# A change to a kernel

A Trainium2 kernel in raw Bass. Each change is traced through the code before it is run; then its result is given, and at the end why.

## The inputs

From the reference program:

~~~python
kernel_name = 'mk_early_fusion_embed_d2_tok_img768_r4_28ceae'
~~~

The reference program's inputs, by name, type and shape:

~~~text
x: float32 [32, 3, 96, 96]
x_txt: int32 [32, 128]
mask_BS_i2_0: int32 [32, 128]
L0_tok_W_repr: float32 [5, 3]
L0_tok_b_repr: float32 [5]
L0_tok_W_proj: float32 [5, 192, 256]
L0_tok_b_proj: float32 [5, 192]
L0_txt_token_table: float32 [8000, 192]
L0_txt_segm_table: float32 [3, 192]
L0_attn_Wqkv: float32 [576, 192]
L0_attn_Wproj: float32 [192, 192]
L0_attn_Wv: float32 [16, 256]
L0_attn_bv: float32 [16]
L0_ffn_gate_weight: float32 [8, 192]
L0_ffn_w1: float32 [8, 192, 768]
L0_ffn_b1: float32 [8, 768]
L0_ffn_w2: float32 [8, 768, 192]
L0_ffn_b2: float32 [8, 192]
L1_attn_Wq: float32 [192, 192]
L1_attn_bq: float32 [192]
L1_attn_Wk: float32 [192, 192]
L1_attn_bk: float32 [192]
L1_attn_Wv: float32 [192, 192]
L1_attn_bv: float32 [192]
L1_attn_Wo: float32 [192, 192]
L1_attn_bo: float32 [192]
L1_attn_rel_emb: float32 [65, 16]
L1_ffn_gate_w: float32 [8, 192]
L1_ffn_gate_b: float32 [8]
L1_ffn_W1: float32 [8, 192, 192]
L1_ffn_B1: float32 [8, 192]
L1_ffn_W3: float32 [8, 192, 192]
L1_ffn_B3: float32 [8, 192]
L1_ffn_W2: float32 [8, 96, 192]
L1_ffn_B2: float32 [8, 192]
L1_ffn_Ws1: float32 [192, 192]
L1_ffn_Bs1: float32 [192]
L1_ffn_Ws3: float32 [192, 192]
L1_ffn_Bs3: float32 [192]
L1_ffn_Ws2: float32 [96, 192]
L1_ffn_Bs2: float32 [192]
~~~

## The kernel

This version passes the check below. Parts that the changes do not touch are left out, as marked.

~~~python
from contextlib import ExitStack
import numpy as np
import concourse.bass as bass
from concourse import mybir
F32 = mybir.dt.float32
I32 = mybir.dt.int32
BF16 = mybir.dt.bfloat16
ALU = mybir.AluOpType
ACT = mybir.ActivationFunctionType
AX = mybir.AxisListType.X
B = 32
NI = 36
NT = 128
T = NI + NT
S = B * T
# ... lines 16 to 18 left out
NH = 12
HG = NH // G
HS = D // NH
# ... lines 22 to 25 left out
TOWN = (80, 84)
# ... lines 27 to 31 left out
def pipelined(eng, first, second, third, beside):
    def around(b, p, with_third, with_first):
        def place(at):
            for kind, part in beside.get(at, ()):
                if kind == "third" and with_third:
                    third[part](b, p)
                if kind == "first" and with_first:
                    first[part](b + 2, p)
        second(b + 1, 1 - p, place)
    for part in first:
        part(0, 0)
    around(-1, 1, False, True)
    for p in range(2):
        around(p, p, True, True)
    with eng.Fori(1, B // 2 - 1) as pair:
        for p in range(2):
            around(pair * 2 + p, p, True, True)
    around(B - 2, 0, True, False)
    for part in third:
        part(B - 1, 1)
# ... lines 52 to 59 left out
def rows_of(h, b, j, n):
    return h[bass.ds(b * T + T0[j], n), :]
@stage
def build_attention0(nc, h_in, h_out, v0_rows, c):
    with ExitStack() as ctx:
# ... lines 65 to 91 left out
        v0x = [sb(f"v0x{p}", [128, NH, T]) for p in range(2)]
# ... lines 93 to 101 left out
        lg = sb("lg", [TR, 2 * NH, NC])
        lmax = sb("lmax", [TR, 2 * NH])
        lsum = sb("lsum", [TR, 2 * NH])
        rsum = sb("rsum", [TR, 2 * NH])
        ex = sb("ex", [TR, 2 * NH, NC])
        att = [sb(f"att{p}", [TR, 2 * NH, NC]) for p in range(2)]
        att_t = sb("att_t", [NG, G, T])
        vd_t = sb("vd_t", [NG, G, GF])
        tail_part = sb("tail_part", [GF, G, T])
        ct = sb("ct", [GF, G, T])
        hres = sb("hres", [TR, 2, D])
        hnew = sb("hnew", [TR, 2, D])
        p_x = ps("p_x", [128, 512])
        p_q = ps("p_q", [128, 2, 512])
        p_e = ps("p_e", [128, 3, 512])
        p_v = ps("p_v", [128, 512])
        p_a = ps("p_a", [128, 512])
        p_xt = p_x[0:GF, 0:G * T].rearrange("p (g t) -> p g t", g=G)
        p_vd = p_x[0:NG, 0:G * GF].rearrange("p (g f) -> p g f", g=G)
        p_vt = p_v[0:GF, 0:G * T].rearrange("p (g t) -> p g t", g=G)
        p_at = p_a[0:NG, 0:G * T].rearrange("p (g t) -> p g t", g=G)
        p_o = p_a[0:TR, 0:2 * D].rearrange("p (j f) -> p j f", j=2)
        p_c = p_q[0:GF, 0, 0:G * T].rearrange("p (g t) -> p g t", g=G)
        p_w = p_q[0:GF, 1, 0:G * T].rearrange("p (g t) -> p g t", g=G)
        const_in = sem("const_in")
        cleared = sem("cleared")
        h_in_sem = sem("h_in")
        hres_in = sem("hres_in")
        h_stored = sem("h_stored")
        aggr_in = sem("aggr_in")
        aggr = sem("aggr")
        rstd_ready = sem("rstd_ready")
        pool0 = sem("pool0")
        xn_ready = sem("xn_ready")
        xt_done = sem("xt_done")
        xt_copied = sem("xt_copied")
        qkv_done = sem("qkv_done")
        qkv_copied = sem("qkv_copied")
        spread_done = sem("spread_done")
        v0_stored = sem("v0_stored")
        v0_spread = sem("v0_spread")
        outer_ready = sem("outer_ready")
        bilin_done = sem("bilin_done")
        vt_copied = sem("vt_copied")
        k_summed = sem("k_summed")
        v_summed = sem("v_summed")
        soft = sem("soft")
        ktail_ready = sem("ktail_ready")
        vtail_ready = sem("vtail_ready")
        kdiag_ready = sem("kdiag_ready")
        qk_ready = sem("qk_ready")
        logits_done = sem("logits_done")
        lg_shifted = sem("lg_shifted")
        exp_done = sem("exp_done")
        att_ready = sem("att_ready")
        vdiag_ready = sem("vdiag_ready")
        turned = sem("turned")
        turned_copied = sem("turned_copied")
        ctx_done = sem("ctx_done")
        vec2 = sem("vec2")
        ct_ready = sem("ct_ready")
        proj_done = sem("proj_done")
        hnew_ready = sem("hnew_ready")
        consts = [(ident[:], c["ident"]), (wqkv[:], c["wqkv"]), (wproj[:], c["wproj"]),
                  (spread[:], c["spread"]), (bv[:], c["bv"]), (reset[:], c["reset"]),
                  (head_mask[:], c["head_mask"]), (tail_rows[:], c["tail_rows"]), (set_mask[:], c["set_mask"]),
                  (wv_pad[:, :, 5 * HS:6 * HS], c["wv"])]
        block = ctx.enter_context(nc.Block())
        @block.sync
        def _(sp):
            sp.wait_ge(cleared, 4)
            for dst, src in consts:
                sp.dma_start(dst, src).then_inc(const_in, 16)
            def first(b, p):
                wait_reuse(sp, xn_ready, b)
                for j in range(2):
                    sp.dma_start(hb[:, j, :], rows_of(h_in, b, j, TR)).then_inc(h_in_sem, 16)
            def second(b, p, place):
                place(0)
            def residual(b, p):
# ... lines 182 to 191 stand in the diff
                for g in range(G):
                    sp.dma_start(v0_rows[g * GF:(g + 1) * GF, :], qkv[p][:, 2 * G + g, :]).then_inc(v0_stored, 16)
                wait_reuse(sp, outer_ready, NH * (b - 1))
                sp.wait_ge(v0_stored, 32 * b + 32)
# ... lines 196 to 204 stand in the diff
            nc.gpsimd.memset(kdiag[:], 0.0).then_inc(cleared, 1)
            nc.gpsimd.memset(vdiag[0][:], 0.0).then_inc(cleared, 1)
            nc.gpsimd.memset(vdiag[1][:], 0.0).then_inc(cleared, 1)
            nc.gpsimd.memset(half[:], -0.5).then_inc(cleared, 1)
            nc.gpsimd.memset(eps[:], EPS).then_inc(cleared, 1)
            pool.wait_ge(cleared, 6)
            def first(b, p):
                pool.wait_ge(aggr, 2 * b + 2)
                nc.gpsimd.tensor_tensor(var_eps[:], mean_var[:, :, 1], eps[:], ALU.add).then_inc(pool0, 1)
                pool.wait_ge(pool0, b + 1)
                nc.gpsimd.tensor_tensor(rstd[:], var_eps[:], half[:], ALU.pow).then_inc(rstd_ready, 1)
            def second(b, p, place):
                pool.wait_ge(ktail_ready, 2 * b + 2)
                wait_reuse(pool, logits_done, b)
                nc.gpsimd.tensor_tensor(qk_tail[:], qkv[p][:, 0:2, :], ktail[:], ALU.mult).then_inc(qk_ready, 1)
                place(0)
            pipelined(pool, [first], second, [], {0: [("first", 0)]})
        @block.vector
        def _(dve):
            dve.wait_ge(const_in, 16 * len(consts))
            dve.wait_ge(cleared, 6)
            def first(b, p):
                dve.wait_ge(h_in_sem, 32 * b + 32)
                for j in range(2):
                    nc.vector.bn_stats(stats[:, j, :], hb[:, j, :]).then_inc(aggr_in, 1)
                dve.wait_ge(aggr_in, 2 * b + 2)
                nc.vector.tensor_copy(carrier[:], half[:, 0:1])
                for j in range(2):
                    nc.vector.bn_aggr(mean_var[:, j, :], stats[:, j, :]).then_inc(aggr, 1)
            def normalise(b, p):
                dve.wait_ge(rstd_ready, b + 1)
                wait_reuse(dve, xt_done, b)
                for j in range(2):
                    i = nc.vector.tensor_scalar(xn[:, j, :], hb[:, j, :], mean_var[:, j, 0:1], rstd[:, j:j + 1],
                                                ALU.subtract, ALU.mult)
                i.then_inc(xn_ready, 1)
            def sums(b, src, tail, scanned, sets, summed, diag):
                for g in range(G):
                    nc.vector.tensor_tensor_scan(tail[:, g, :], reset[:], src[:, g, :], 0.0, ALU.mult, ALU.add
                                                 ).then_inc(scanned, 1)
                dve.wait_ge(scanned, 2 * b + 2)
                nc.vector.tensor_copy(sets[:, :, 0:10], tail[:, :, 15:160:16]).then_inc(summed, 1)
                dve.wait_ge(summed, 4 * b + 1)
                nc.vector.tensor_tensor(sets[:, :, 10:15], sets[:, :, 0:10:2], sets[:, :, 1:10:2], ALU.add
                                        ).then_inc(summed, 1)
                dve.wait_ge(summed, 4 * b + 2)
                nc.vector.tensor_tensor(sets[:, :, 15:17], sets[:, :, 10:14:2], sets[:, :, 11:14:2], ALU.add
                                        ).then_inc(summed, 1)
                dve.wait_ge(summed, 4 * b + 3)
                nc.vector.tensor_tensor(sets[:, :, 17:18], sets[:, :, 15:16], sets[:, :, 16:17], ALU.add
                                        ).then_inc(summed, 1)
                dve.wait_ge(summed, 4 * b + 4)
                return [nc.vector.tensor_tensor(diag[:, g, :, 0:NS],
                                                sets[:, g:g + 1, :].broadcast_to([GF, HG, NS]),
                                                head_mask[:].unsqueeze(2).broadcast_to([GF, HG, NS]), ALU.mult)
                        for g in range(G)][-1]
            def k_sums(b, p):
                dve.wait_ge(qkv_copied, 2 * b + 2)
                wait_reuse(dve, logits_done, b)
                wait_reuse(dve, qk_ready, b)
                sums(b, qkv[p][:, 2:4, :], ktail, ktail_ready, ksets, k_summed, kdiag).then_inc(kdiag_ready, 1)
            def v_sums(b, p):
                dve.wait_ge(vt_copied, b + 1)
                sums(b, vt, vtail[p], vtail_ready, vsets, v_summed, vdiag[p]).then_inc(vdiag_ready, 1)
            def products(b, p, h):
                dve.wait_ge(spread_done, NH * b + h + 1)
                wait_reuse(dve, bilin_done, NH * b + h - 2)
                nc.vector.tensor_tensor(outer[h % 3][:], p_e[:, h % 3, 0:2 * T].rearrange("p (a t) -> p a t", a=2),
                                        v0x[p][:, h, :].unsqueeze(1).broadcast_to([128, 2, T]), ALU.mult
# ... lines 274 to 280 stand in the diff
                for j in range(2):
                    nc.vector.scalar_tensor_tensor(
                        lg[:, j * NH:(j + 1) * NH, :],
                        p_a[0:TR, j * 228:(j + 1) * 228].rearrange("p (h s) -> p h s", h=NH), SCALE,
                        set_mask[:, j:j + 1, :].broadcast_to([TR, NH, NC]), ALU.mult, ALU.add).then_inc(soft, 1)
                dve.wait_ge(soft, 5 * b + 2)
                nc.vector.tensor_reduce(lmax[:], lg[:], AX, ALU.max).then_inc(soft, 1)
# ... lines 288 to 308 stand in the diff
                dve.wait_ge(ctx_done, b + 1)
                nc.vector.tensor_tensor(tail_part[:], p_w, vtail[p][:], ALU.mult).then_inc(vec2, 1)
                dve.wait_ge(vec2, b + 1)
                nc.vector.tensor_tensor(ct[:], tail_part[:], p_c, ALU.add).then_inc(ct_ready, 1)
            def residual(b, p):
                dve.wait_ge(proj_done, b + 1)
                dve.wait_ge(hres_in, 32 * b + 32)
# ... lines 316 to 322 stand in the diff
            def copy_xt(b, p):
                act.wait_ge(xt_done, b + 1)
                nc.scalar.copy(xt[:], p_xt).then_inc(xt_copied, 1)
            def copy_qkv(i):
                def part(b, p):
                    act.wait_ge(qkv_done, 2 * b + i + 1)
                    nc.scalar.copy(qkv[p][:, 3 * i:3 * i + 3, :],
                                   p_q[0:GF, i, 0:3 * T].rearrange("p (o t) -> p o t", o=3)).then_inc(qkv_copied, 1)
                return part
            def second(b, p, place):
                for h in range(7):
                    place(h)
                act.wait_ge(lg_shifted, b + 1)
                wait_reuse(act, att_ready, b)
                nc.scalar.activation(ex[:], lg[:], ACT.Exp).then_inc(exp_done, 1)
                for h in range(7, NH):
                    place(h)
                act.wait_ge(bilin_done, NH * b + NH)
                wait_reuse(act, vdiag_ready, b)
                nc.scalar.activation(vt[:], p_vt, ACT.Identity, bias=bv[:]).then_inc(vt_copied, 1)
            def copy_turned(b, p):
# ... lines 344 to 351 stand in the diff
            pe.wait_ge(cleared, 6)
            def first(b, p):
                pe.wait_ge(xn_ready, b + 1)
                wait_reuse(pe, turned_copied, 2 * b - 2)
                wait_reuse(pe, xt_copied, b)
                for g in range(G):
                    for j in range(2):
                        mm = nc.tensor.transpose(p_xt[:, g, T0[j]:T0[j] + TR], xn[:, j, g * GF:(g + 1) * GF],
                                                 ident[0:TR, 0:TR])
                mm.then_inc(xt_done, 1)
            def project_in(b, p):
                pe.wait_ge(xt_copied, b + 1)
                wait_reuse(pe, ct_ready, b - 1)
                wait_reuse(pe, qkv_copied, 2 * b)
                for i in range(2):
                    for o in range(3):
                        for k in range(G):
                            mm = nc.tensor.matmul(p_q[0:GF, i, o * T:(o + 1) * T],
                                                  wqkv[:, k, (3 * i + o) * GF:(3 * i + o + 1) * GF], xt[:, k, :],
                                                  start=(k == 0), stop=(k == G - 1))
                    mm.then_inc(qkv_done, 1)
            def heads_out(b, p, h):
                g, hh = h // HG, h % HG
                wait_reuse(pe, outer_ready, NH * b + h - 2)
                for a in range(2):
                    mm = nc.tensor.matmul(p_e[:, h % 3, a * T:(a + 1) * T], spread[:, hh, a, :], qkv[p][:, 2 + g, :],
                                          start=True, stop=True)
                mm.then_inc(spread_done, 1)
            def contract(b, h):
                g, hh = h // HG, h % HG
                pe.wait_ge(outer_ready, NH * b + h + 1)
                if h == 0:
                    wait_reuse(pe, vt_copied, b)
                for a in range(2):
                    mm = nc.tensor.matmul(p_vt[:, g, :], wv_pad[:, a, (5 - hh) * HS:(11 - hh) * HS],
                                          outer[h % 3][:, a, :], start=(hh == 0 and a == 0),
                                          stop=(hh == HG - 1 and a == 1))
                mm.then_inc(bilin_done, 1)
            def logits(b, p):
                pe.wait_ge(kdiag_ready, b + 1)
                pe.wait_ge(qk_ready, b + 1)
                wait_reuse(pe, turned_copied, 2 * b)
                wait_reuse(pe, hnew_ready, b - 1)
                for j in range(2):
                    for g in range(G):
                        at = j * 228 + g * NG
                        nc.tensor.matmul(p_a[0:TR, at:at + NG], qkv[p][:, g, T0[j]:T0[j] + TR],
                                         kdiag[:, g, :, :].rearrange("p h s -> p (h s)"), start=True, stop=False)
                        mm = nc.tensor.matmul(p_a[0:TR, at + NS:at + NG:NC], qk_tail[:, g, T0[j]:T0[j] + TR],
                                              head_mask[:], start=False, stop=True)
                mm.then_inc(logits_done, 1)
            def second(b, p, place):
                pe.wait_ge(qkv_copied, 2 * b + 2)
                if isinstance(b, int) and b == 0:
                    heads_out(b, p, 0)
                    heads_out(b, p, 1)
                for h in range(NH):
                    if h + 2 < NH:
                        heads_out(b, p, h + 2)
                    elif not (isinstance(b, int) and b == B - 1):
                        pe.wait_ge(qkv_copied, 2 * b + 4)
                        heads_out(b + 1, 1 - p, h + 2 - NH)
                    if h == 3:
                        logits(b, p)
                    contract(b, h)
                    place(h)
            def turn(b, p):
                pe.wait_ge(att_ready, b + 1)
                pe.wait_ge(vdiag_ready, b + 1)
                pe.wait_ge(xt_copied, b + 2 if not isinstance(b, int) else min(b + 2, B))
                wait_reuse(pe, hnew_ready, b)
                for g in range(G):
                    nc.tensor.transpose(p_vd[:, g, :], vdiag[p][:, g, :, :].rearrange("p h s -> p (h s)"),
                                        ident[0:GF, 0:GF])
                    for j in range(2):
                        mm = nc.tensor.transpose(
                            p_at[:, g, T0[j]:T0[j] + TR],
                            att[p][:, j * NH + g * HG:j * NH + (g + 1) * HG, :].rearrange("p h s -> p (h s)"),
                            ident[0:TR, 0:TR])
                mm.then_inc(turned, 1)
            def context(b, p):
                pe.wait_ge(turned_copied, 2 * b + 2)
                pe.wait_ge(qkv_copied, 2 * b + 4 if not isinstance(b, int) else min(2 * b + 4, 2 * B))
                for g in range(G):
                    nc.tensor.matmul(p_c[:, g, :], vd_t[:, g, :], att_t[:, g, :], start=True, stop=True)
                    mm = nc.tensor.matmul(p_w[:, g, :], tail_rows[:], att_t[:, g, :], start=True, stop=True)
                mm.then_inc(ctx_done, 1)
            def project_out(b, p):
                pe.wait_ge(ct_ready, b + 1)
                pe.wait_ge(lg_shifted, b + 2 if not isinstance(b, int) else min(b + 2, B))
                for j in range(2):
                    for g in range(G):
                        mm = nc.tensor.matmul(p_o[:, j, :], ct[:, g, T0[j]:T0[j] + TR], wproj[:, g, :],
# ... lines 445 to 451 stand in the diff
QR = NH * QB
QG = 3
REL_W = T + (NQ - 1) * QB
V0 = (HG - 1) * HS
VW = V0 + HS + V0
@stage
def build_attention1(nc, h_in, h_out, c):
    with ExitStack() as ctx:
        def sb(name, shape):
            return ctx.enter_context(nc.sbuf_tensor("a1_" + name, shape, F32))
        def ps(name, shape):
            return ctx.enter_context(nc.psum_tensor("a1_" + name, shape, F32))
        def sem(name):
            return nc.alloc_semaphore(name="a1_" + name)
        ident = sb("ident", [128, 128])
        wqk = sb("wqk", [GF, G, 2 * D])
        wv = sb("wv", [GF, G, D])
        wo = sb("wo", [GF, G, D])
        bqk = sb("bqk", [GF, 2 * G])
        bv = sb("bv", [TR, D])
        bo = sb("bo", [TR, D])
        spread = sb("spread", [GF, HG, 128])
        query_mask = sb("query_mask", [128, TP])
        head_mask = sb("head_mask", [GF, HG])
        rel = sb("rel", [128, REL_W])
        half = sb("half", [TR, 2])
        eps = sb("eps", [TR, 2])
        carrier = sb("carrier", [TR, 1])
        hb = sb("hb", [TR, 2, D])
        stats = sb("stats", [TR, 2, 6])
        mean_var = sb("mean_var", [TR, 2, 2])
        var_eps = sb("var_eps", [TR, 2])
        rstd = sb("rstd", [TR, 2])
        xn = sb("xn", [TR, 2, D])
        xt = [sb(f"xt{p}", [GF, G, T]) for p in range(2)]
        qk = [sb(f"qk{p}", [GF, 2 * G, TP]) for p in range(2)]
        q_heads = [sb(f"q_heads{p}", [GF, G, NQ, NH, QB]) for p in range(2)]
        q_block = [sb(f"q_block{p}", [128, NQ, NH, QB]) for p in range(2)]
        v_pad = [sb(f"v_pad{p}", [TR, 2, NH, VW]) for p in range(2)]
        ntop = sb("ntop", [QR, NQ])
        ex = [sb(f"ex{i}", [QR, QG, T]) for i in range(3)]
        esum = sb("esum", [QR, NQ])
        rsum = sb("rsum", [QR, NQ])
        ex_t = [sb(f"ex_t{p}", [TR, 2, NH, TP]) for p in range(2)]
        ct = sb("ct", [GF, G, T])
        hres = sb("hres", [TR, 2, D])
        hbias = sb("hbias", [TR, 2, D])
        hnew = sb("hnew", [TR, 2, D])
        p_x = ps("p_x", [128, 512])
        p_q = ps("p_q", [128, 2, 512])
        p_s = ps("p_s", [128, 2, 512])
        p_t = ps("p_t", [128, 2, 512])
        p_c = ps("p_c", [128, 512])
        p_xt = p_x[0:GF, 0:G * T].rearrange("p (g t) -> p g t", g=G)
        p_o = p_x[0:TR, 0:2 * D].rearrange("p (j f) -> p j f", j=2)
        p_ct = p_c[0:GF, 0:G * TP].rearrange("p (g t) -> p g t", g=G)
        const_in = sem("const_in")
        cleared = sem("cleared")
        h_in_sem = sem("h_in")
        hres_in = sem("hres_in")
        h_stored = sem("h_stored")
        stats_ready = sem("stats_ready")
        aggr = sem("aggr")
        pool0 = sem("pool0")
        rstd_ready = sem("rstd_ready")
        xn_ready = sem("xn_ready")
        xt_done = sem("xt_done")
        xt_copied = sem("xt_copied")
        qk_done = sem("qk_done")
        qk_copied = sem("qk_copied")
        q_heads_ready = sem("q_heads_ready")
        spread_done = sem("spread_done")
        q_block_ready = sem("q_block_ready")
        v_done = sem("v_done")
        v_ready = sem("v_ready")
        scores_done = sem("scores_done")
        ntop_ready = sem("ntop_ready")
        exp_done = sem("exp_done")
        turned = sem("turned")
        turned_copied0 = sem("turned_copied0")
# ... lines 532 to 539 left out
        hnew_ready = sem("hnew_ready")
# ... lines 541 to 547 left out
        def _(sp):
            for dst, src in consts:
                sp.dma_start(dst, src).then_inc(const_in, 16)
            def first(b, p):
                wait_reuse(sp, xn_ready, b)
                for j in range(2):
                    sp.dma_start(hb[:, j, :], rows_of(h_in, b, j, TR)).then_inc(h_in_sem, 16)
            def second(b, p, place):
                place(0)
            def residual(b, p):
                wait_reuse(sp, hbias_ready, b)
                for j in range(2):
                    sp.dma_start(hres[:, j, :], rows_of(h_in, b, j, TR)).then_inc(hres_in, 16)
            def store(b, p):
                sp.wait_ge(hnew_ready, b + 1)
                for j in range(2):
                    sp.dma_start(rows_of(h_out, b, j, TOWN[j]), hnew[0:TOWN[j], j, :]).then_inc(h_stored, 16)
            pipelined(sp, [first], second, [residual, store],
                      {0: [("third", 0), ("first", 0), ("third", 1)]})
            sp.wait_ge(h_stored, 32 * B)
        @block.gpsimd
        def _(pool):
# ... lines 570 to 595 left out
            def second(b, p, place):
                place(0)
            def add_bias(b, p):
                pool.wait_ge(hres_in, 32 * b + 32)
                wait_reuse(pool, hnew_ready, b)
                nc.gpsimd.tensor_tensor(hbias[:], hres[:], bo[:].unsqueeze(1).broadcast_to([TR, 2, D]), ALU.add
                                        ).then_inc(hbias_ready, 1)
            pipelined(pool, [first, split_heads], second, [add_bias],
                      {0: [("third", 0), ("first", 0), ("first", 1)]})
        @block.vector
        def _(dve):
# ... lines 607 to 634 left out
            def second(b, p, place):
                dve.wait_ge(v_done, b + 1)
                wait_reuse(dve, context_done, b - 1)
                for j in range(2):
                    i = nc.vector.tensor_tensor(v_pad[p][:, j, :, V0:V0 + HS],
                                                p_o[:, j, :].rearrange("p (h e) -> p h e", h=NH),
                                                bv[:].rearrange("p (h e) -> p h e", h=NH), ALU.add)
# ... lines 642 to 651 left out
                def copy_turned(k):
# ... lines 653 to 657 left out
                for k in range(NG3 + 2):
# ... lines 659 to 667 left out
                    if k >= 2:
                        copy_turned(k - 2)
                    place(k)
            def residual(b, p):
                dve.wait_ge(proj_done, b + 1)
                dve.wait_ge(hbias_ready, b + 1)
                wait_reuse(dve, h_stored, 32 * b)
                nc.vector.tensor_tensor(hnew[:], p_o, hbias[:], ALU.add).then_inc(hnew_ready, 1)
            pipelined(dve, [first, normalise] + [block_queries(i) for i in range(4)], second, [residual],
                      {0: [("first", 0)], 2: [("first", 1)], 3: [("third", 0)], 6: [("first", 2), ("first", 3)],
                       7: [("first", 4), ("first", 5)]})
        @block.scalar
        def _(act):
# ... lines 681 to 683 left out
            def copy_xt(b, p):
# ... lines 685 to 691 left out
            def second(b, p, place):
                def copy_turned(k):
# ... lines 694 to 699 left out
                for k in range(NG3 + 2):
# ... lines 701 to 708 left out
                    if k >= 2:
                        copy_turned(k - 2)
                    place(k)
# ... lines 712 to 715 left out
            pipelined(act, [copy_xt, copy_qk], second, [copy_ct],
                      {1: [("third", 0)], 4: [("first", 0)], 5: [("first", 1)]})
        @block.tensor
        def _(pe):
            pe.wait_ge(const_in, 16 * len(consts))
            pe.wait_ge(cleared, 8)
            def first(b, p):
                pe.wait_ge(xn_ready, b + 1)
                wait_reuse(pe, hnew_ready, b - 1)
# ... lines 725 to 749 left out
            def second(b, p, place):
                wait_reuse(pe, hnew_ready, b - 1)
# ... lines 752 to 779 left out
                for k in range(NG3 + 2):
# ... lines 781 to 784 left out
                    place(k)
            def context(g):
                def part(b, p):
# ... lines 788 to 791 left out
                    for h in range(HG):
                        for j in range(2):
                            mm = nc.tensor.matmul(
                                p_ct[:, g, :], v_pad[p][0:TOWN[j], j, g * HG + h, V0 - h * HS:V0 - h * HS + GF],
                                ex_t[p][0:TOWN[j], j, g * HG + h, :], start=(h == 0 and j == 0),
# ... lines 797 to 800 left out
            def project_out(b, p):
                pe.wait_ge(ct_copied, b + 1)
                pe.wait_ge(v_ready, b + 2 if not isinstance(b, int) else min(b + 2, B))
# ... lines 804 to 808 left out
            pipelined(pe, [first, project_in] + [spread_queries(i) for i in range(4)], second,
                      [context(0), context(1), project_out],
                      {0: [("third", 0)], 1: [("third", 1)], 3: [("third", 2)], 4: [("first", 0)],
# ... lines 812 to 986 left out
        before = sb("before", [128, E0 * NTILE])
# ... lines 988 to 1143 left out
def build_dispatch(nc, pre, w2_rows, c, t, h_out, rows):
    with ExitStack() as ctx:
# ... lines 1146 to 1160 left out
        before = sb("before", [128, E, NTILE])
# ... lines 1162 to 1194 left out
        def _(sp):
# ... lines 1196 to 1198 left out
            sp.dma_start(h_out[0:S, :].rearrange("(t p) f -> p t f", p=128), t["h"][:]).then_inc(stored, 16)
# ... lines 1200 to 1202 left out
            sp.dma_start(h_out[S:S + 256, :].rearrange("(t p) f -> p t f", p=128), zeros[:, :, 0:D]
# ... lines 1204 to 1306 left out
def build_sparse0(nc, c, t, rows, h_out):
    with ExitStack() as ctx:
# ... lines 1309 to 1351 left out
        def _(pool):
# ... lines 1353 to 1371 left out
            def step(i, s):
# ... lines 1373 to 1376 left out
                for a in range(2):
                    nc.gpsimd.indirect_dma_start(h_out[:, :],
# ... lines 1379 to 1388 left out
        def _(dve):
# ... lines 1390 to 1393 left out
            def copy_xt(i, s):
                dve.wait_ge(turned, SL * i + s + 1)
                nc.vector.tensor_copy(xt[s % 2][:], p_xt).then_inc(xt_copied, 1)
            def step(i, s):
# ... lines 1398 to 1406 left out
                if nxt:
                    copy_xt(*nxt)
# ... lines 1409 to 1424 left out
            copy_xt(0, 0)
# ... lines 1426 to 1438 left out
        def _(pe):
# ... lines 1440 to 1457 left out
            def second(i, s, k):
# ... lines 1459 to 1468 left out
            def step(i, s):
                nxt = ahead(i, s, 1)
                for k in range(M0):
# ... lines 1472 to 1475 left out
                    second(i, s, k)
# ... lines 1477 to 1482 left out
def build_sparse1(nc, c, t, rows, h_out):
    with ExitStack() as ctx:
# ... lines 1485 to 1537 left out
        def _(pool):
# ... lines 1539 to 1557 left out
            def step(i, s):
# ... lines 1559 to 1562 left out
                for a in range(2):
                    nc.gpsimd.indirect_dma_start(h_out[:, :],
# ... lines 1565 to 1624 left out
        def _(act):
            def copy_xt(i, s):
                act.wait_ge(turned, SL * i + s + 1)
                nc.scalar.copy(xt[s % 2][:], p_xt).then_inc(xt_copied, 1)
            def step(i, s):
# ... lines 1630 to 1637 left out
                if nxt:
                    copy_xt(*nxt)
# ... lines 1640 to 1642 left out
            copy_xt(0, 0)
            in_rounds(act, step)
        @block.tensor
        def _(pe):
# ... lines 1647 to 1669 left out
            def second(i, s):
# ... lines 1671 to 1677 left out
            def step(i, s):
# ... lines 1679 to 1681 left out
                second(i, s)
# ... lines 1683 to 1691 left out
def build_shared(nc, c, t, h_acc, h_out):
    with ExitStack() as ctx:
# ... lines 1694 to 1730 left out
        def _(sp):
# ... lines 1732 to 1738 left out
            def store(i, n):
                sp.wait_ge(added, i + 1)
                sp.dma_start(h_out.rearrange("(t p) f -> p t f", p=128)[:, bass.ds(i * CH, n), :],
                             h[:, bass.ds(i * CH, n), :]).then_inc(stored, 16)
            over_chunks(sp, load)
            over_chunks(sp, store)
# ... lines 1745 to 1793 left out
        def _(pe):
# ... lines 1795 to 1808 left out
            def second(i, n):
# ... lines 1810 to 1817 left out
            second(0, CH)
            with pe.Fori(1, NCH - 1) as i:
                first(i + 1, CH)
                second(i, CH)
            first(NCH, NTILE - NCH * CH)
            second(NCH - 1, CH)
            second(NCH, NTILE - NCH * CH)
def build_moe(nc, layer, h_in, h_out, c):
# ... lines 1826 to 1828 left out
    h_acc = h_out if layer == 0 else nc.dram_tensor("h_acc1", (S + 256, D), F32, kind="Internal").ap()
    with ExitStack() as ctx:
# ... lines 1831 to 1846 left out
        if layer == 1:
            build_shared(nc, c, t, h_acc, h_out)
# ... lines 1849 to 1855 left out
IT = [(3 * i, min(BI, B - 3 * i)) for i in range(-(-B // BI))]
TB = 4
@stage
def build_embed(nc, h_out, c, token_table, segm_table):
    with ExitStack() as ctx:
# ... lines 1861 to 1864 left out
        pix = sb("pix", [128, KI, B * NI])
# ... lines 1866 to 1872 left out
        ids = [sb(f"ids{k}", [NT, B], I32) for k in range(2)]
        below = [sb(f"below{k}", [NT, B]) for k in range(2)]
        row = [sb(f"row{k}", [NT, B], I32) for k in range(2)]
        tok = sb("tok", [NT, B, D])
        seg = sb("seg", [NT, B, D])
# ... lines 1878 to 1888 left out
        gathered = [sem(f"gathered{i}") for i in range(B // TB)]
# ... lines 1890 to 1895 left out
        h3 = h_out.rearrange("(b t) f -> b t f", t=T)
        block = ctx.enter_context(nc.Block())
        @block.sync
        def _(sp):
# ... lines 1900 to 1912 left out
            for i in range(B // TB):
# ... lines 1914 to 1918 left out
            sp.wait_ge(text_stored, 16 * (B // TB))
        @block.gpsimd
        def _(pool):
            nc.gpsimd.memset(ones[:], 1.0).then_inc(ones_ready, 1)
            pool.wait_ge(rows_ready, 2)
            for b in range(B):
# ... lines 1925 to 1929 left out
        def _(dve):
# ... lines 1931 to 1954 left out
            for i in range(B // TB):
# ... lines 1956 to 1998 left out
def layout(x):
# ... lines 2000 to 2005 left out
    pix = x["x"].reshape(B, CIN, side, 16, side, 16).transpose(1, 3, 5, 0, 2, 4)
    c["em_pix"] = pix.reshape(KI, 128, B * NI)
# ... lines 2008 to 2088 left out
def kernel(**inputs):
# ... lines 2090 to 2099 left out
    return r.results[0]["out"].reshape(B, T, D)
~~~

## The check

Each version is built for the chip and then run in the instruction-level simulator with its race detector on. The run must end, and the outputs must be finite and agree with the reference within bounds. A version can fail by a data race, a semaphore race, a deadlock, NaN or inf, wrong values, a read of memory that it has not written, or a refusal by the build. The simulator fills memory that was never written with NaN and refuses most reads of bytes that still belong to an earlier tile. The race detector takes semaphore waits and drains, with what follows from them, as order. Queue order serves between TensorE's matmuls and transposes, except in the row-tile case below; on another engine it does not order a compute instruction's write after an earlier compute instruction's read, whatever the distance. It also counts as data races, when nothing orders them, two engines on one PSUM bank and 32-partition quadrant, reads included; two matmuls from different row tiles of one tiling mode into one bank and quadrant; and two Pool instructions in which different Q7 cores both read or both write the same 16 partitions, the cores being counted from each operand's start partition. A wait on an engine's compute instruction covers its earlier compute instructions. Most reads of SBUF or PSUM bytes last written under another tensor's name are refused, padding included.

## Change 1, to the kernel above

~~~diff
--- before.py
+++ after.py
@@ -182,10 +182,6 @@
                 wait_reuse(sp, hnew_ready, b)
                 for j in range(2):
                     sp.dma_start(hres[:, j, :], rows_of(h_in, b, j, TR)).then_inc(hres_in, 16)
-            def store(b, p):
-                sp.wait_ge(hnew_ready, b + 1)
-                for j in range(2):
-                    sp.dma_start(rows_of(h_out, b, j, TOWN[j]), hnew[0:TOWN[j], j, :]).then_inc(h_stored, 16)
             def spread_v0(b, p):
                 sp.wait_ge(qkv_copied, 2 * b + 2)
                 wait_reuse(sp, v0_spread, 128 * b)
@@ -196,9 +192,8 @@
                 for i in range(8):
                     sp.dma_start(v0x[p][i * HS:(i + 1) * HS, :, :], v0_rows.rearrange("(h j) t -> j h t", j=HS)
                                  ).then_inc(v0_spread, 16)
-            pipelined(sp, [first, spread_v0], second, [residual, store],
-                      {0: [("third", 0), ("first", 0), ("first", 1), ("third", 1)]})
-            sp.wait_ge(h_stored, 32 * B)
+            pipelined(sp, [first, spread_v0], second, [residual],
+                      {0: [("third", 0), ("first", 0), ("first", 1)]})
         @block.gpsimd
         def _(pool):
             nc.gpsimd.memset(wv_pad[:], 0.0).then_inc(cleared, 1)
@@ -274,7 +269,7 @@
                                         ).then_inc(outer_ready, 1)
             def second(b, p, place):
                 dve.wait_ge(v0_spread, 128 * b + 128)
-                for h in range(6):
+                for h in range(5):
                     products(b, p, h)
                     place(h)
                 dve.wait_ge(logits_done, b + 1)
@@ -288,21 +283,21 @@
                 dve.wait_ge(soft, 5 * b + 3)
                 nc.vector.tensor_tensor(lg[:], lg[:], lmax[:].unsqueeze(2).broadcast_to([TR, 2 * NH, NC]),
                                         ALU.subtract).then_inc(lg_shifted, 1)
-                for h in range(6, 8):
+                for h in range(5, 7):
                     products(b, p, h)
                     place(h)
                 dve.wait_ge(exp_done, b + 1)
                 nc.vector.reduce_sum(lsum[:], ex[:], AX).then_inc(soft, 1)
-                products(b, p, 8)
-                place(8)
+                products(b, p, 7)
+                place(7)
                 dve.wait_ge(soft, 5 * b + 4)
                 nc.vector.reciprocal(rsum[:], lsum[:]).then_inc(soft, 1)
-                products(b, p, 9)
+                products(b, p, 8)
                 dve.wait_ge(soft, 5 * b + 5)
                 nc.vector.tensor_tensor(att[p][:], ex[:], rsum[:].unsqueeze(2).broadcast_to([TR, 2 * NH, NC]),
                                         ALU.mult).then_inc(att_ready, 1)
-                place(9)
-                for h in range(10, NH):
+                place(8)
+                for h in range(9, NH):
                     products(b, p, h)
                     place(h)
             def context(b, p):
@@ -316,7 +311,7 @@
                 wait_reuse(dve, h_stored, 32 * b)
                 nc.vector.tensor_tensor(hnew[:], p_o, hres[:], ALU.add).then_inc(hnew_ready, 1)
             pipelined(dve, [first, normalise, k_sums], second, [v_sums, context, residual],
-                      {1: [('third', 0)], 2: [('first', 0)], 4: [('first', 1)], 5: [('third', 1)], 9: [('first', 2)], 10: [('third', 2)]})
+                      {0: [('first', 0)], 1: [('third', 0), ('first', 1)], 4: [('third', 1)], 9: [('third', 2), ('first', 2)]})
         @block.scalar
         def _(act):
             act.wait_ge(const_in, 16 * len(consts))
@@ -344,8 +339,13 @@
                 act.wait_ge(turned, b + 1)
                 nc.scalar.copy(vd_t[:], p_vd).then_inc(turned_copied, 1)
                 nc.scalar.copy(att_t[:], p_at).then_inc(turned_copied, 1)
-            pipelined(act, [copy_xt, copy_qkv(0), copy_qkv(1)], second, [copy_turned],
-                      {2: [('third', 0)], 5: [('first', 0)], 7: [('first', 1), ('first', 2)]})
+            def store(b, p):
+                act.wait_ge(hnew_ready, b + 1)
+                for j in range(2):
+                    act.dma_start(rows_of(h_out, b, j, TOWN[j]), hnew[0:TOWN[j], j, :]).then_inc(h_stored, 16)
+            pipelined(act, [copy_xt, copy_qkv(0), copy_qkv(1)], second, [copy_turned, store],
+                      {2: [('third', 0), ('first', 0)], 5: [('first', 1), ('first', 2)], 11: [('third', 1)]})
+            act.wait_ge(h_stored, 32 * B)
         @block.tensor
         def _(pe):
             pe.wait_ge(const_in, 16 * len(consts))
@@ -445,7 +445,7 @@
                                               start=(g == 0), stop=(g == G - 1))
                 mm.then_inc(proj_done, 1)
             pipelined(pe, [first, project_in], second, [turn, context, project_out],
-                      {2: [('third', 0)], 4: [('third', 1)], 5: [('first', 0)], 7: [('first', 1)], 9: [('third', 2)]})
+                      {2: [('third', 0), ('first', 0)], 3: [('third', 1)], 5: [('first', 1)], 8: [('third', 2)]})
 QB = 8
 NQ = -(-T // QB)
 TP = NQ * QB
~~~

### Trace

1. Hunks in diff order.
 - SP: `store` leaves, with its final `sp.wait_ge(h_stored, 32 * B)`; the beside map loses `("third", 1)`.
 - DVE `second`: the lead run of `products` goes from 6 to 5, and every later group moves down by one. Touches `outer`, `p_e`, `outer_ready`.
 - DVE map: `first` 2→0, `normalise` 4→1 (after `v_sums`), `context` 5→4, `residual` 10→9, with `k_sums` after it.
 - ACT: gains `store` on `hnew`, `h_out`, `h_stored`, placed at 11, and the final wait. `copy_xt` moves 5→2 and both `copy_qkv` 7→5, so they now precede the exp.
 - PE map: `first` 5→2 (after `turn`), `context` 4→3, `project_in` 7→5, `project_out` 9→8. Banks `p_x`, `p_q`, `p_a`.

2. Index convention. In `around(b, p)`, `second` runs batch n = b+1, third parts run n-1, first parts run n+1. First trip n=0 has no third; the last `around(B - 2, 0, True, False)` has n=31 and no first; then the third parts run for 31.

3. Products coverage. 0-4, 5-6, 7, 8, 9-11: twelve calls, each h once and in order, so `outer_ready` reaches 12n+12. `place` is called for 0-11, the one for 8 after `att`. The `soft` increments stay two, reduce_max, reduce_sum, reciprocal: five per batch, waits 5b+2 to 5b+5 unchanged in order. The regrouping closes as consistent.

4. Could DVE reach `logits_done` too early for PE, with only five products? PE at h=3 runs `heads_out(5)`, whose reuse wait is 12n+3 (products 0-2), then `logits`, then `contract(b, 3)` needing product 3. DVE has products 0-4 behind it. Before that wait comes `context(n-1)`, needing `ctx_done` n from PE's place 3, right after contract 3. No product beyond 4 is needed, so both waits are met.

5. PE's place 2: `turn(n-1)` then `first(n+1)`. `turn` needs `vdiag_ready` n, from DVE place 1, and `att_ready` n, from the previous `second`. `first(n+1)` needs `xn_ready` n+2, from `normalise` at DVE place 1, and `wait_reuse(pe, turned_copied, 2 * b - 2)` = 2n. Does ACT supply 2n before blocking on `xt_done` n+2? Its list at 2 is `[('third', 0), ('first', 0)]`, so `copy_turned(n-1)` comes first. Reversed, they would lock; as written they do not. `p_x` is thus free of ACT reads of `p_vd` when the new transposes write it.

6. DVE's place 1 needs `rstd_ready` n+2. Pool's `second(n)` needs `ktail_ready` 2n+2 (from `k_sums(n)`, one trip earlier) and logits n-1, then `first(n+1)` at its place 0 needs `aggr` 2n+4, from DVE place 0. DVE place 0 needs `h_in_sem` 32(n+1)+32; SP issues it after `residual(n-1)`, which waits `hnew_ready` n-1, set in DVE's previous trip, place 9. The `v_sums(n-1)` ahead of it needs `vt_copied` n, from the end of ACT's previous trip. No backward edge.

7. ACT blocks at place 5 on `qkv_done` 2n+4 before issuing exp(n). Does PE's `project_in(n+1)` depend on exp? PE reaches place 5 after contract 5, needing product 5, which DVE issues after `lg_shifted` and before `dve.wait_ge(exp_done, b + 1)`. `heads_out(7)` needs products to 4. `project_in` also needs `xt_copied` n+2 (ACT place 2) and `ct_ready` n (DVE place 4). None of them needs exp, so no cycle.

8. Later in the trip: PE place 8 `project_out(n-1)` needs `lg_shifted` n+1 and `ct_ready` n; contract 8 needs product 8, issued before `att`. DVE product 9 needs `heads_out(9)` at PE h=7. Then DVE place 9 `residual(n-1)` needs `proj_done` n, met at PE place 8. `k_sums(n+1)` needs `qkv_copied` 2n+4 from ACT place 5. PE h=10 then needs the same copies and product 10, which follows. ACT place 11 needs `hnew_ready` n, met at DVE place 9, and only then copies `vt`, which the next trip's contract 0 and `v_sums` await. No circle.

9. The moved store. `act.dma_start` issues from the ACT queue, which the Trainium skill's DMA page lists as an HWDGE issuer; this is a plain SBUF-to-DRAM copy without a cast. Its source `hnew` is written by `residual` and ordered by `act.wait_ge(hnew_ready, b + 1)`. Overwrite: `wait_reuse(dve, h_stored, 32 * b)`, two increments of 16 per batch, so all stores of b-1 have landed. Can store b's increments fill that wait? They need `hnew_ready` b+1, issued after it, so no mixed count. SP no longer waits on these stores; the last drain is `act.wait_ge(h_stored, 32 * B)` = 1024 with all 64 DMAs issued. SP's last load, `hres`, is awaited by DVE.

10. PSUM sharing. `p_q`: `context(n-1)` writes after `qkv_copied` 2n+2; `project_in(n+1)` overwrites after `ct_ready` n, so DVE's `p_w` and `p_c` reads are over. ACT reads `p_q` bank 0 while PE writes bank 1: different banks. `p_a`: `turn(n-1)` after `hnew_ready` n-1; `logits(n)` after `turned_copied` 2n; `project_out(n-1)` after `lg_shifted` n+1; `turn(n)` after `hnew_ready` n. Every handover has a wait.

11. SBUF reuse with the earlier copies. `qkv[p]` for n+1 replaces n-1: `qkv_done` comes from a PE matmul behind logits n-1, itself behind `kdiag_ready` and `qk_ready`; the v0 DMAs of n-1 precede `v0_spread`, hence products, hence PE. `xt` is rewritten after `xt_done` n+2, issued behind `project_in(n)` on PE. `v0x[p]` keeps its wait on `outer_ready` 12(b-1).

12. DVE write-after-read, where queue order does not serve. `stats`: bn_aggr(n) is behind `rstd_ready`, awaited in `normalise(n)`. `mean_var`: `normalise(n)` is behind `xn_ready`, SP's load and `h_in_sem`. `xn`: `wait_reuse(dve, xt_done, b)`. `vsets`: ACT's wait on `vdiag_ready` before `vt`, then `vt_copied`. `tail_part` and `ct`: PE's `context(n-1)` stands behind `project_in(n)` (`ct_ready` n-1) and `project_out(n-2)`, and `ctx_done` covers both. `rsum`: exp waits `att_ready`, DVE waits `exp_done`. `ksets` and `kdiag`: `logits_done` n+1. All ordered.

13. Ends. n=0: `turned_copied` 0 and `ct_ready` 0 are reuse waits at zero; n=0's `first(1)` needs only `xt_copied` 1. Tail: `min(b + 2, B)` and `min(2 * b + 4, 2 * B)` cap at 32 and 64; `copy_turned(31)`, `store(31)`, `context` and `residual(31)` follow in dependency order. The body of `wait_reuse` is left out; it is used here only as its name and arguments show.

14. Weighing. No cycle, unguarded bank or miscounted semaphore was found. The riskiest new access is ACT's DMA read of `hnew`, closed by `act.wait_ge(hnew_ready, b + 1)` and `wait_reuse(dve, h_stored, 32 * b)`; the riskiest order is PE's early `first`, closed by ACT's `[('third', 0), ('first', 0)]`. The forecast is a pass.

Verdict before the run: it passes the check (chance of passing: 91 in 100).

### Result

The version passed the check.

## Why change 1 passed

A near version deadlocked:

~~~text
DeadlockException: Deadlock detected!
simulate(): machine quiescent with 47 timeline(s) still parked — deadlock:
  core 0 I-1014: parked on SemWait { wait: SyncWait { sync_type: semaphore, id: 127, ant_name: Some("a0_logits_done"), wait_mode: sem_ge_imm, wait_value: Some(2), wait_reg: None }, receive_overhead_ns: 7 }
  core 0 I-1655: parked on SemWait { wait: SyncWait { sync_type: semaphore, id: 132, ant_name: Some("a0_turned"), wait_mode: sem_ge_imm, wait_value: Some(1), wait_reg: None }, receive_overhead_ns: 8 }
[cut]
~~~

From that version to this one (the hunks that bear on the fault; 4 others are left out):

~~~diff
--- before.py
+++ after.py
@@ -446,5 +446,5 @@
                 mm.then_inc(proj_done, 1)
             pipelined(pe, [first, project_in], second, [turn, context, project_out],
-                      {3: [('third', 0)], 5: [('third', 1)], 6: [('first', 0)], 8: [('first', 1)], 10: [('third', 2)]})
+                      {2: [('third', 0), ('first', 0)], 3: [('third', 1)], 5: [('first', 1)], 8: [('third', 2)]})
 QB = 8
 NQ = -(-T // QB)
~~~

The tightest edge lies inside PE's own stream. `logits(b, p)` waits with `wait_reuse(pe, turned_copied, 2 * b)`, and those counts come from ACT's `copy_turned(b - 1)`, which waits for PE's `turn(b - 1)`. In `second`, `if h == 3: logits(b, p)` stands before `contract(b, h)` and `place(h)`, so `turn` must sit at place 2 or earlier. This version's PE map keeps it there with `{2: [('third', 0), ('first', 0)], ...`.

The near version has `{3: [('third', 0)], ...`. At n=1, PE reaches `logits(1)` wanting `turned_copied` 2, while `turn(0)` waits behind it in the same stream. ACT then parks on `a0_turned` at 1 and DVE on `a0_logits_done` at 2, exactly the two printed waits. PE's own parked wait is not among the printed lines, so its identity is a deduction from the code, though a tight one. The rule is from the code: a wait cannot be met by an instruction that its own in-order stream issues later.

ACT's pairing also holds: at place 2 `copy_turned` precedes `copy_xt`, so `first(n+1)`, which waits for `turned_copied` 2n, gets its counts before ACT blocks on `xt_done`.

On a chip. No chip run of this version is shown, and a pass in the simulator leaves that open.

The trace in hindsight. The forecast was right. Step 5 came nearest: it has `turn(n-1)` at place 2 and ACT copying first. It tests that only against `first`, however. Step 4 lists what PE needs at h=3 without `turned_copied`, and step 10 cites "`logits(n)` after `turned_copied` 2n" without checking that `turn` precedes `logits` in the stream, the edge the near run breaks.

One clause of step 13 is false as written: "n=0's `first(1)` needs only `xt_copied` 1". It also waits `pe.wait_ge(xn_ready, b + 1)`, which is 2.

The reuse waits rested on the left-out body of `wait_reuse`, as step 13 says. The result settles for the simulator the cycle checks of steps 4 to 8 and the moved store of step 9.

To carry over. When parts are moved between places in a software-pipelined engine stream, check for each wait in the fixed body that the part which leads to its increment is placed before it in that same stream, as `turn` must be before `logits` at h=3.
